# A change to a kernel

A Trainium2 kernel in raw Bass. Each change is traced through the code before it is run; then its result is given, and at the end why.

## The inputs

From the reference program:

~~~python
kernel_name = 'mk_xattn_ffn_d1_seqx_r8_817af8'
~~~

The reference program's inputs, by name, type and shape:

~~~text
x: float32 [8, 256, 128]
ctx_1024: float32 [8, 256, 128]
L0_xattn_Wi_w: float32 [8, 384]
L0_xattn_Wi_b: float32 [8]
L0_xattn_Wf_w: float32 [8, 384]
L0_xattn_Wf_b: float32 [8]
L0_xattn_gn_w: float32 [128]
L0_xattn_gn_b: float32 [128]
L0_ffn_router_w: float32 [128, 8]
L0_ffn_w1: float32 [8, 128, 128]
L0_ffn_w2: float32 [8, 128, 128]
L0_ffn_shared_gate_up: float32 [128, 256]
L0_ffn_shared_down: float32 [128, 128]
L0_ffn_shared_gate_w: float32 [128, 1]
~~~

## The kernel

This version passes the check below. Parts that the changes do not touch are left out, as marked.

~~~python
import numpy as np
from contextlib import ExitStack
import concourse.bass as bass
from concourse import mybir
B, S, D = 8, 256, 128
H, HD = 8, 16
E = 8
P = 128
C = 64
NT = B * S // P
TPB = S // P
NC = S // C
VW = HD + 1
HW = H * VW
BH = B * H
GRP = 4
NG = NT // GRP
HB = B // 2
HR = HB * H
EPS = 1e-5
NEG = -1e30
K_ID, K_BLK, K_TRI, K_IOTA, K_ONE, K_EPS, K_HALF = 0, 128, 136, 200, 208, 209, 210
K_MASK = K_HALF + 16
K_COLS = K_MASK + H * VW
def xattn_moe(nc, x_d, ctx_d, wi_d, wf_d, bi_d, bf_d, gnw_d, gnb_d, router_d, gate_d, w1_d, w2_d, gu_d,
# ... lines 26 to 29 left out
    with ctx:
# ... lines 31 to 35 left out
        sel = sb("sel", [64, E + 1, P], f16)
        xs = sb("xs", [P, NT, D])
# ... lines 38 to 53 left out
        w1 = sb("w1", [P, E + 2, D])
        w12 = sb("w12", [P, 2, E + 2, D], f16)
        w2 = sb("w2", [P, E + 1, D])
        wr = sb("wr", [P, E + 1])
        wr2 = sb("wr2", [P, 2, E + 1], f16)
        st1 = sb("st1", [P, NT, 6])
# ... lines 60 to 69 left out
        mm = sb("mm", [BH, S])
# ... lines 71 to 78 left out
        mb = sb("mb", [P, 2, TPB, H, C])
# ... lines 80 to 88 left out
        sq = sb("sq", [P, TPB * H, HD])
        vs = sb("vs", [P, TPB * H])
        ve = sb("ve", [P, TPB * H])
        rstd = sb("rstd", [P, TPB * H])
# ... lines 93 to 124 left out
        neghalf = const[:, K_HALF:K_HALF + 16]
        bank = [ctx.enter_context(nc.psum_tensor(f"bank{i}", [P, 512], f32)) for i in range(8)]
# ... lines 127 to 131 left out
        consts_in, gatew_in, gn_in, ffn_in = sem("consts_in"), sem("gatew_in"), sem("gn_in"), sem("ffn_in")
        x_in = [sem(f"x_in{g}") for g in range(NG)]
        ctx_in = [sem(f"ctx_in{g}") for g in range(NG)]
        m_out, m_in, q_in, out_done = sem("m_out"), [sem("m_in0"), sem("m_in1")], \
# ... lines 136 to 138 left out
        qT_done, kT_done, qT_hi, kT_hi, qT_lo, kT_lo = (sem(n) for n in (
            "qT_done", "kT_done", "qT_hi", "kT_hi", "qT_lo", "kT_lo"))
        qT_copied = sem("qT_copied")
# ... lines 142 to 145 left out
        m_ready, negR_ready, md_ready, fac_ready = sem("m_ready"), sem("negR_ready"), sem("md_ready"), \
            sem("fac_ready")
        tokT_done, tok_ready = sem("tokT_done"), sem("tok_ready")
        w1_hi, w1_lo = sem("w1_hi"), sem("w1_lo")
        dve_chain, pool_chain = sem("dve_chain"), sem("pool_chain")
        expo0_ready = sem("expo0_ready")
        kw_ready, expo_ready, decay_ready, xg_ready = sem("kw_ready"), sem("expo_ready"), \
            sem("decay_ready"), sem("xg_ready")
        scores_done, ct_ready, ct_hi, ct_lo = sem("scores_done"), sem("ct_ready"), sem("ct_hi"), sem("ct_lo")
        state_done, cst_ready, intra_done, inter_done, y_ready = sem("state_done"), sem("cst_ready"), \
            sem("intra_done"), sem("inter_done"), sem("y_ready")
        vc_ready, back_copied, cT_hi = sem("vc_ready"), sem("back_copied"), sem("cT_hi")
        yw_ready, sq_ready, ve_ready, rstd_ready = sem("yw_ready"), sem("sq_ready"), sem("ve_ready"), \
            sem("rstd_ready")
# ... lines 160 to 174 left out
        def store(sp, b):
            sp.wait_ge(ob_ready, b + 1)
            sp.dma_start(o_v[:, b * TPB:(b + 1) * TPB, :], ob[:, b % 2]).then_inc(out_done[b % 2], 16)
        def normalise(dve, g):
            dve.wait_ge(rstd1_ready, g + 1)
            for t in range(g * GRP, (g + 1) * GRP):
# ... lines 181 to 186 stand in the diff
                tok[:, T_G + t, b, :].rearrange("p (h o) -> p h o", o=1).to_broadcast([P, H, C]), ALU.add)
        def minus_m(eng, k, ts):
            ddf = dd[:, k, ts].rearrange("p t h i -> p (t h i)")
            return eng.tensor_tensor(ddf, ddf, mb[:, k, ts].rearrange("p t h i -> p (t h i)"), ALU.subtract)
        def ct_low(eng, k):
            return eng.tensor_tensor(
                ct2[:, k, 1].rearrange("p t h i -> p (t h i)"), ct[:, k].rearrange("p t h i -> p (t h i)"),
                ct2[:, k, 0].rearrange("p t h i -> p (t h i)"), ALU.subtract)
# ... lines 195 to 197 left out
        def _(sp):
            def tiles(g):
                a = g * GRP
                sp.dma_start(xs[:, a:a + GRP, :], x_v[:, a:a + GRP, :]).then_inc(x_in[g], 16)
                sp.dma_start(cx[:, a:a + GRP, :], c_v[:, a:a + GRP, :]).then_inc(ctx_in[g], 16)
            tiles(0)
            sp.dma_start(const[:, :], const_d).then_inc(consts_in, 16)
            tiles(1)
            sp.dma_start(wg[0:H, :], wi_d).then_inc(gatew_in, 16)
            sp.dma_start(wg[H:2 * H, :], wf_d).then_inc(gatew_in, 16)
            sp.dma_start(bi[:, :], bi_d).then_inc(gatew_in, 16)
            sp.dma_start(bf[:, :], bf_d).then_inc(gatew_in, 16)
            tiles(2)
# ... lines 211 to 223 stand in the diff
                sp.wait_ge(qT_hi, g + 1)
                sp.wait_ge(qT_lo, g + 1)
                if b >= 2:
                    sp.wait_ge(scores_done, TPB * (b - 1))
                for h in range(H):
# ... lines 229 to 260 stand in the diff
            for b in range(B - 2, B):
                store(sp, b)
            for k in range(2):
                sp.wait_ge(out_done[k], 16 * (B // 2))
        @block.gpsimd
        def _(pool):
            G = nc.gpsimd
            G.memset(v2[:, 0, :, :, HD:VW], 1.0).then_inc(ones_set, 1)
            G.memset(v2[:, 1, :, :, HD:VW], 0.0).then_inc(ones_set, 1)
            G.memset(wk[:, :, :], 0.0).then_inc(ones_set, 1)
            G.memset(wq[:, 0:C], 0.0).then_inc(ones_set, 1)
            G.memset(ti[0:C, 0, :, :], 0.0).then_inc(ones_set, 1)
            G.memset(cT2[:, :], 0.0).then_inc(ones_set, 1)
            G.memset(qblk[:, 1].rearrange("p a h s -> p (a h s)").bitcast(f32), 0.0).then_inc(zeros_set, 1)
            pool.wait_ge(consts_in, 16)
            def inverse_root(g):
                pool.wait_ge(var1_ready, g + 1)
                s = slice(g * GRP, (g + 1) * GRP)
                G.tensor_tensor(rs1[:, s], ve1[:, s], neghalf[:, 0:GRP], ALU.pow).then_inc(rstd1_ready, 1)
            def values_low(g):
                pool.wait_ge(v_hi, g + 1)
                a = slice(g * GRP, (g + 1) * GRP)
                G.tensor_tensor(v2[:, 1, a, :, 0:HD], vc[:, a].rearrange("p t (h d) -> p t h d", h=H),
                                v2[:, 0, a, :, 0:HD], ALU.subtract).then_inc(v_lo, 1)
            def masked_g(b):
                if b >= 2:
                    pool.wait_ge(ct_ready, TPB * (b - 1))
                if b == HB:
                    pool.wait_ge(tok_ready, 2)
                for t in range(TPB if b >= 1 else 1):
                    ins = mask_tile(G, b, t)
                ins.then_inc(pool_chain, 1)
            def exponent(b):
                k = b % 2
                pool.wait_ge(pool_chain, b + 1)
                pool.wait_ge(m_in[k], 32 * (b // 2 + 1))
                minus_m(G, k, slice(0, TPB if b >= 1 else 1)).then_inc(expo_ready, 1)
            def weighted_values(b):
                k = b % 2
                pool.wait_ge(vc_ready, b * TPB // GRP + 1)
                if b >= 2:
                    pool.wait_ge(state_done, b - 1)
                for v in range(4):
                    a = b * TPB + (1 if v == 3 else 0)
                    G.tensor_tensor(
                        kw[:, k, v, :, 0:HD], vc[:, a].rearrange("p (h d) -> p h d", h=H),
                        tok[:, T_WK + v, b, :].rearrange("p (h o) -> p h o", o=1).to_broadcast([P, H, HD]),
                        ALU.mult)
                G.tensor_copy(kw[:, k, :, :, HD], tok[:, T_WK:T_WK + 4, b, :]).then_inc(kw_ready, 1)
            def residual_bias(b):
                if b >= 2:
                    pool.wait_ge(x2_ready, b - 1)
                for t in range(TPB):
                    ins = G.tensor_tensor(xg[:, b % 2, t], xs[:, b * TPB + t], gnb[:, :], ALU.add)
                ins.then_inc(xg_ready, 1)
            def times_weight(b):
                pool.wait_ge(y_ready, b + 1)
                if b >= 1:
                    pool.wait_ge(x2_ready, b)
# ... lines 320 to 326 stand in the diff
                pool.wait_ge(back_copied, b + 1)
                G.tensor_tensor(ob[:, b % 2], ob[:, b % 2], x2[:, b % 2], ALU.add).then_inc(ob_ready, 1)
# ... lines 329 to 361 stand in the diff
                finish(b)
        @block.scalar
        def _(act):
            A = nc.scalar
            A.preload_act_table_set("natural_log_exp_and_others")
            def values_high(g):
                act.wait_ge(vc_ready, g + 1)
                a = slice(g * GRP, (g + 1) * GRP)
                A.copy(v2[:, 0, a, :, 0:HD], vc[:, a].rearrange("p t (h d) -> p t h d", h=H)).then_inc(v_hi, 1)
            def ctx_high(g):
                s = slice(g * GRP * P, (g + 1) * GRP * P)
                act.wait_ge(kT_done, g + 1)
                A.copy(kT2[:, 0, s], CBANK[g][:, :]).then_inc(kT_hi, 1)
            def q_high(g):
# ... lines 376 to 381 stand in the diff
                act.wait_ge(gatew_in, 64)
                act.wait_ge(gateT_done, hf + 1)
                A.activation(absf[r, :], bank[6][r, S:2 * S], ACT.Abs, bias=bf[r, :]).then_inc(abs_ready, 1)
                act.wait_ge(abs_ready, hf + 1)
                A.activation(ef[r, :], absf[r, :], ACT.Exp, scale=-1.0).then_inc(act_chain, 1)
                act.wait_ge(act_chain, hf + 1)
                A.activation(lf[r, :], ef[r, :], ACT.Ln, bias=one[r, :]).then_inc(ln_ready, 1)
            def factors(hf):
                r = slice(hf * HR, (hf + 1) * HR)
                act.wait_ge(negR_ready, hf + 1)
                for n in range(NC - 1):
                    A.activation(wk[r, n, 0:(n + 1) * C], gg[r, 0:(n + 1) * C], ACT.Exp,
                                 bias=negR[r, n:n + 1])
                    A.activation(wq[r, (n + 1) * C:(n + 2) * C], mm[r, (n + 1) * C:(n + 2) * C],
                                 ACT.Exp, bias=mm[r, (n + 1) * C - 1:(n + 1) * C], scale=-1.0)
                act.wait_ge(md_ready, hf + 1)
                A.activation(em[r, :], md[r, :], ACT.Exp, scale=-1.0).then_inc(fac_ready, 1)
            def decay(b):
                act.wait_ge(expo_ready, b + 1)
                if b == 0:
                    act.wait_ge(expo0_ready, 1)
                f = dd[:, b % 2].rearrange("p t h i -> p (t h i)")
                A.activation(f, f, ACT.Exp).then_inc(decay_ready, 1)
            def ct_high(b):
                k = b % 2
                act.wait_ge(ct_ready, TPB * (b + 1))
                if b >= 2:
                    act.wait_ge(intra_done, TPB * (b - 1))
                A.copy(ct2[:, k, 0].rearrange("p t h i -> p (t h i)"),
                       ct[:, k].rearrange("p t h i -> p (t h i)")).then_inc(ct_hi, 1)
            def xn_high(b):
                act.wait_ge(xnT_done, b + 1)
                A.copy(xnT2[:, 0], pX[:, 0:S]).then_inc(xnT_hi, 1)
            def router_exp(b):
                act.wait_ge(lm_ready, b + 1)
                A.activation(ex[:, :, :], lm[:, :, :], ACT.Exp).then_inc(ex_ready, 1)
            def silu(b, s):
                n = HSESS * b + s
                act.wait_ge(hid_done, n + 1)
                if n >= 2:
                    act.wait_ge(hc_ready, n - 1)
                w = 2 * S if s < HSESS - 1 else S
                A.activation(hh[:, n % 2].rearrange("p e s -> p (e s)")[:, 0:w], pH[n % 2][:, 0:w],
                             ACT.Silu).then_inc(silu_ready, 1)
            ctx_high(0)
# ... lines 427 to 446 stand in the diff
            def experts_sum(b):
                act.wait_ge(down_done, HSESS * (b + 1))
                A.copy(yT[:, :], pY[:, 0:S]).then_inc(yT_ready, 1)
            def back_copy(b):
                act.wait_ge(back_done, b + 1)
# ... lines 452 to 488 stand in the diff
            experts_sum(B - 1)
            back_copy(B - 1)
        @block.tensor
        def _(pe):
            PAIR = ((0, 0), (1, 0), (0, 1))
            pe.wait_ge(consts_in, 16)
            def turn_ctx(g):
                pe.wait_ge(ctx_in[g], 16)
                for t in range(GRP):
                    ins = pe.transpose(CBANK[g][:, t * P:(t + 1) * P], cx[:, g * GRP + t], ident)
                ins.then_inc(kT_done, 1)
            def turn_q(g):
                pe.wait_ge(q_ready, g + 1)
                for t in range(GRP):
                    ins = pe.transpose(QBANK[g][:, t * P:(t + 1) * P], q[:, g * GRP + t, :], ident)
                ins.then_inc(qT_done, 1)
            def gates(g):
                pe.wait_ge(qT_lo, g + 1)
                pe.wait_ge(kT_lo, g + 1)
                for t in range(g * GRP, (g + 1) * GRP):
                    o = bank[4][:, t * 16:(t + 1) * 16]
                    s = slice(t * P, (t + 1) * P)
                    for j, src in enumerate((qT2, kT2)):
                        for i, (u, v) in enumerate(PAIR):
                            ins = pe.matmul(o, src[:, u, s], wg2[:, v, j],
                                            start=(i + j == 0), stop=(i == 2 and j == 1))
                return ins
            def turn_gates(hf):
                n = hf + 1
                pe.wait_ge(gtok_ready, n)
                for i in range(2):
                    for t in range(TPB):
                        ins = pe.transpose(bank[6][0:n * HR, (i * TPB + t) * P:(i * TPB + t + 1) * P],
                                           gtok[:, i, t, 0:n * HB].rearrange("p b h -> p (b h)"), ident)
                ins.then_inc(gateT_done, 1)
            def turn_factors(hf):
                r = slice(hf * HR, (hf + 1) * HR)
                pe.wait_ge(fac_ready, hf + 1)
                pe.wait_ge(md_ready, hf + 1)
                if hf:
                    pe.wait_ge(tok_ready, hf)
                parts = [gg[r, 0:P], gg[r, P:S], em[r, 0:P], em[r, P:S], wq[r, 0:P], wq[r, P:S],
                         wk[r, 0, 0:P], wk[r, 1, 0:P], wk[r, 2, 0:P], wk[r, 2, P:S]]
                for i, part in enumerate(parts):
                    ins = pe.transpose(bank[7][:, i * HR:(i + 1) * HR], part, ident[r, r])
                ins.then_inc(tokT_done, 1)
# ... lines 535 to 540 stand in the diff
                    for half in range(2):
                        n = 2 * t + half
                        a = b * S + n * C
                        ins = pe.matmul(pS[t][half * C:(half + 1) * C, :], kT2[:, u, a:a + C],
                                        qblk[:, k, v, :, n * C:(n + 1) * C],
                                        start=(i == 0), stop=(i == 2))
                ins.then_inc(scores_done, 1)
            def states(b):
                k = b % 2
                pe.wait_ge(kw_ready, b + 1)
                if b >= 1:
                    pe.wait_ge(y_ready, b)
                pe.matmul(pC[:, 0:3 * HW], cx[:, b * TPB], kw[:, k, 0:3].rearrange("p n h v -> p (n h v)"),
                          start=True, stop=False)
                pe.matmul(pC[:, 2 * HW:3 * HW], cx[:, b * TPB + 1], kw[:, k, 3].rearrange("p h v -> p (h v)"),
                          start=False, stop=True).then_inc(state_done, 1)
            def intra(b, t, hs):
                k = b % 2
                if t == 0 and hs[0] == 0:
                    pe.wait_ge(ct_lo, b + 1)
                    pe.wait_ge(v_lo, b * TPB // GRP + 1)
                    if b >= 1:
                        pe.wait_ge(y_ready, b)
# ... lines 564 to 573 left out
            def inter(b):
                k = b % 2
                pe.wait_ge(cst_ready, b + 1)
                for n in range(1, NC):
                    t, half = n // 2, n % 2
# ... lines 579 to 582 left out
            def xn_turn(b):
                pe.wait_ge(xn_ready, b + 1)
                pe.wait_ge(ct_ready, TPB * min(b + 2, B))
                for t in range(TPB):
                    ins = pe.transpose(pX[:, t * P:(t + 1) * P], xn[:, t], ident)
                ins.then_inc(xnT_done, 1)
            def logits(b):
                pe.wait_ge(xnT_lo, b + 1)
                for t in range(TPB):
                    s = slice(t * P, (t + 1) * P)
                    for i, (u, v) in enumerate(PAIR):
                        ins = pe.matmul(pX[:, S + t * (E + 1):S + (t + 1) * (E + 1)], xnT2[:, u, s], wr2[:, v],
                                        start=(i == 0), stop=(i == 2))
                ins.then_inc(logits_done, 1)
            def comb_turn(b):
                pe.wait_ge(comb_ready, b + 1)
                for t in range(TPB):
                    ins = pe.transpose(pX[0:E + 1, S + t * P:S + (t + 1) * P], comb[:, t], ident)
                ins.then_inc(combT_done, 1)
            def hidden(b, s):
# ... lines 603 to 612 left out
            def weights(b, s):
# ... lines 614 to 622 left out
            def down(b, s):
# ... lines 624 to 627 left out
                for j in range(2 if s < HSESS - 1 else 1):
                    e = 2 * s + j
                    ins = pe.matmul(pY[:, 0:S], w2[:, e], hc[:, n % 2, j], start=(e == 0), stop=(e == E))
# ... lines 631 to 648 left out
            gates(0)
            gates(1).then_inc(gates_done, 1)
            turn_gates(0)
            turn_q(2)
            scores(0, 0)
# ... lines 654 to 719 stand in the diff
            V = nc.vector
            chain = [0]
            def step(ins):
                chain[0] += 1
                ins.then_inc(dve_chain, 1)
                return chain[0]
            def settle(n=None):
                dve.wait_ge(dve_chain, chain[0] if n is None else n)
            def link(ins):
                step(ins)
                settle()
            def over(ap, n):
                m = ap.shape[1]
                return ap.rearrange("p (m o) -> p m o", o=1).to_broadcast([ap.shape[0], m, n])
# ... lines 734 to 751 stand in the diff
                dve.wait_ge(gates_done, hf + 1)
                src = bank[4][:, 0:2 * H * NT].rearrange("p (b t g h) -> p b t g h", b=B, t=TPB, g=2)
                bs = slice(hf * HB, (hf + 1) * HB)
                for i in range(2):
                    for t in range(TPB):
                        ins = V.tensor_copy(gtok[:, i, t, bs], src[:, bs, t, i, :])
                ins.then_inc(gtok_ready, 1)
            def gate_rows(hf):
                r = slice(hf * HR, (hf + 1) * HR)
                gi, gf = bank[6][r, 0:S], bank[6][r, S:2 * S]
                dve.wait_ge(abs_ready, hf + 1)
                dve.wait_ge(gatew_in, 64)
                link(V.tensor_scalar(mf[r, :], gf, bf[r, :], 0.0, ALU.add, ALU.min))
                dve.wait_ge(ln_ready, hf + 1)
                link(V.tensor_tensor_scan(csum[r, :], mf[r, :], lf[r, :], 0.0, ALU.add, ALU.subtract))
                link(V.scalar_tensor_tensor(gg[r, :], gi, bi[r, :], csum[r, :], ALU.add, ALU.subtract))
                V.tensor_tensor_scan(mm[r, :], gg[r, :], gg[r, :], -3e38, ALU.max, ALU.max)\
                    .then_inc(m_ready, 1)
                dve.wait_ge(m_ready, hf + 1)
                V.tensor_scalar(negR[r, :], mm[r, C - 1::C], -1.0, None, ALU.mult).then_inc(negR_ready, 1)
                V.tensor_tensor(md[r, :], csum[r, :], mm[r, :], ALU.add).then_inc(md_ready, 1)
            def token_factors(hf):
                dve.wait_ge(tokT_done, hf + 1)
                V.tensor_copy(tok[:, :, hf * HB:(hf + 1) * HB].rearrange("p i b h -> p i (b h)"),
                              bank[7][:, 0:10 * HR].rearrange("p (i r) -> p i r", i=10)).then_inc(tok_ready, 1)
                dve.wait_ge(tok_ready, hf + 1)
            def centre(g):
                dve.wait_ge(ctx_in[g], 16)
                hs, a = slice(g * GRP * H, (g + 1) * GRP * H), slice(g * GRP, (g + 1) * GRP)
                x = cx[:, a].rearrange("p t (h d) -> p (t h) d", h=H)
                link(V.tensor_reduce(vsum[:, hs], x, AX.X, ALU.add))
# ... lines 783 to 818 stand in the diff
                dve.wait_ge(scores_done, TPB * b + t + 1)
                V.scalar_tensor_tensor(ct[:, k, t].rearrange("p h i -> p (h i)"), pS[t][:, :],
                                       HD ** -0.5, dd[:, k, t].rearrange("p h i -> p (h i)"),
                                       ALU.mult, ALU.mult).then_inc(ct_ready, 1)
            def states(b):
                dve.wait_ge(state_done, b + 1)
                if b >= 2:
                    dve.wait_ge(inter_done, b - 1)
                V.tensor_tensor(cst[:, b % 2].rearrange("p n h v -> p n (h v)"),
                                pC[:, 0:3 * HW].rearrange("p (n m) -> p n m", n=3),
                                mask.rearrange("p (o m) -> p o m", o=1).to_broadcast([P, 3, HW]),
                                ALU.mult).then_inc(cst_ready, 1)
            def sums(b):
                dve.wait_ge(inter_done, b + 1)
                step(V.tensor_tensor(ti[C:P, 0], pC[C:P, 0:HW].rearrange("p (h v) -> p h v", h=H),
                                     over(tok[C:P, T_WQ, b, :], VW), ALU.mult))
                link(V.tensor_tensor(ti[:, 1], pC[:, HW:2 * HW].rearrange("p (h v) -> p h v", h=H),
                                     over(tok[:, T_WQ + 1, b, :], VW), ALU.mult))
                dve.wait_ge(intra_done, TPB * (b + 1))
                V.tensor_tensor(y[:, :].rearrange("p t h v -> p (t h v)"), pP[:, 0:2 * HW],
                                ti[:, :].rearrange("p t h v -> p (t h v)"), ALU.add).then_inc(y_ready, 1)
            def variance(b):
                dve.wait_ge(sq_ready, b + 1)
                link(V.tensor_reduce(vs[:, :], sq[:, :, :], AX.X, ALU.add))
                V.scalar_tensor_tensor(ve[:, :], vs[:, :], 1.0 / HD, den2[:, :, :].rearrange("p t h -> p (t h)"),
                                       ALU.mult, ALU.add).then_inc(ve_ready, 1)
            def group_norm(b):
                k = b % 2
                dve.wait_ge(rstd_ready, b + 1)
# ... lines 848 to 863 left out
            def layer_norm(b):
                dve.wait_ge(rs2_ready, b + 1)
                if b >= 1:
                    dve.wait_ge(xnT_done, b)
                for t in range(TPB):
                    ins = V.tensor_scalar(xn[:, t], x2[:, b % 2, t], mv2[:, t, 0:1], rs2[:, t:t + 1],
                                          ALU.subtract, ALU.mult)
                ins.then_inc(xn_ready, 1)
            def xn_low(b):
                dve.wait_ge(xnT_hi, b + 1)
                V.tensor_tensor(xnT2[:, 1], pX[:, 0:S], xnT2[:, 0], ALU.subtract).then_inc(xnT_lo, 1)
            def den_low(b):
                dve.wait_ge(y_ready, b + 1)
                return step(V.scalar_tensor_tensor(den[:, :, :], y[:, :, :, HD], -1.0,
                                                   tok[:, T_EM:T_EM + TPB, b, :], ALU.mult, ALU.max))
            def den_high(n):
                settle(n)
                return step(V.tensor_tensor(den[:, :, :], y[:, :, :, HD], den[:, :, :], ALU.max))
            def den_guard(n):
                settle(n)
                return step(V.tensor_scalar(den[:, :, :], den[:, :, :], 1e-6, None, ALU.add))
            def den_square(n):
                settle(n)
                return step(V.scalar_tensor_tensor(den2[:, :, :], den[:, :, :], EPS, den[:, :, :],
                                                   ALU.mult, ALU.mult))
            def route(f, b):
# ... lines 890 to 925 left out
            def cT_low(b):
                dve.wait_ge(cT_hi, b + 1)
                V.tensor_tensor(cT2[32:32 + E + 1, :], pX[0:E + 1, S:2 * S], cT2[0:E + 1, :], ALU.subtract)\
                    .then_inc(cT_ready, 1)
            def weigh(b, s):
# ... lines 931 to 939 left out
                else:
                    link(V.tensor_tensor(up[:, :], pH[n % 2][:, S:2 * S], hh[:, n % 2, 0], ALU.mult))
                    V.tensor_tensor(hc[:, n % 2, 0], pB[:, 0:S], up[:, :], ALU.mult).then_inc(hc_ready, 1)
            def low_half(b):
                dve.wait_ge(ct_hi, b + 1)
                if b >= 2:
                    dve.wait_ge(intra_done, TPB * (b - 1))
                ct_low(V, b % 2).then_inc(ct_lo, 1)
            for t in range(TPB):
# ... lines 949 to 995 stand in the diff
    c[:, K_ID:K_ID + P] = np.eye(P)
    c[p, K_BLK + p // HD] = 1
    c[:, K_TRI:K_TRI + C] = np.where(np.arange(C)[None, :] < (p % C)[:, None], NEG, 0)
    c[:, K_IOTA:K_IOTA + E] = np.arange(E)
    c[:, K_ONE] = 1
    c[:, K_EPS] = EPS
    c[:, K_HALF:K_HALF + 16] = -0.5
    for h in range(H):
        c[h * HD:(h + 1) * HD, K_MASK + h * VW:K_MASK + (h + 1) * VW] = HD ** -0.5
    sel = np.zeros((64, E + 1, P), np.float16)
    for e in range(E + 1):
        sel[e, e] = 1
        sel[32 + e, e] = 1
    return c, sel
def kernel(**inputs):
# ... lines 1011 to 1016 left out
    const, sel = constants()
# ... lines 1018 to 1029 left out
    args.append(nc.dram_tensor("m_scratch", (NC, BH, C), _mybir.dt.float32, kind="Internal").ap())
# ... lines 1031 to 1034 left out
~~~

## The check

Each version is built for the chip and then run in the instruction-level simulator with its race detector on. The run must end, and the outputs must be finite and agree with the reference within bounds. A version can fail by a data race, a semaphore race, a deadlock, NaN or inf, wrong values, a read of memory that it has not written, or a refusal by the build. The simulator fills memory that was never written with NaN and refuses most reads of bytes that still belong to an earlier tile.

## Change 1, to the kernel above

~~~diff
--- before.py
+++ after.py
@@ -181,6 +181,19 @@
                 ins = nc.vector.tensor_scalar(q[:, t], xs[:, t], mv1[:, t, 0:1], rs1[:, t:t + 1],
                                               ALU.subtract, ALU.mult)
             ins.then_inc(q_ready, 1)
+        def m_copy(eng, hf):
+            r = slice(hf * HR, (hf + 1) * HR)
+            eng.wait_ge(m_ready, hf + 1)
+            eng.dma_start(m_scratch[:, r, :].rearrange("n r i -> r n i"),
+                          mm[r, :].rearrange("r (n i) -> r n i", n=NC)).then_inc(m_out, 16)
+        def m_rows(eng, b):
+            if b >= 2:
+                eng.wait_ge(decay_ready, b - 1)
+            for half in range(2):
+                src = m_scratch[half::2, b * H:(b + 1) * H, :].rearrange("(o t) h i -> o t (h i)", o=1)\
+                    .to_broadcast([C, TPB, H * C])
+                eng.dma_start(mb[half * C:(half + 1) * C, b % 2].rearrange("p t h i -> p t (h i)"),
+                              src).then_inc(m_in[b % 2], 16)
         def mask_tile(eng, b, t):
             return eng.tensor_tensor(
                 dd[:, b % 2, t], tri.rearrange("p (o i) -> p o i", o=1).to_broadcast([P, H, C]),
@@ -211,13 +224,6 @@
             tiles(3)
             sp.dma_start(gnw[:, :], gnw_d).then_inc(gn_in, 16)
             sp.dma_start(gnb[:, :], gnb_d).then_inc(gn_in, 16)
-            sp.dma_start(w1[:, 0:E, :], w1_d.rearrange("e d f -> d e f")).then_inc(ffn_in, 16)
-            sp.dma_start(w1[:, E:E + 2, :], gu_d.rearrange("d (g f) -> d g f", g=2)).then_inc(ffn_in, 16)
-            sp.dma_start(w2[:, 0:E, :], w2_d.rearrange("e f d -> f e d")).then_inc(ffn_in, 16)
-            sp.dma_start(w2[:, E, :], down_d).then_inc(ffn_in, 16)
-            sp.dma_start(wr[:, 0:E], router_d).then_inc(ffn_in, 16)
-            sp.dma_start(wr[:, E:E + 1], gate_d).then_inc(ffn_in, 16)
-            sp.dma_start(sel[:, :, :], sel_d).then_inc(ffn_in, 16)
             def q_planes(b):
                 g = b * TPB // GRP
                 sp.wait_ge(zeros_set, 2)
@@ -229,32 +235,22 @@
                     r = slice(h * HD, (h + 1) * HD)
                     sp.dma_start(qblk[r, b % 2, :, h, :], qT2[r, :, b * S:(b + 1) * S])\
                         .then_inc(q_in[b % 2], 16)
-            def m_rows(b):
-                if b >= 2:
-                    sp.wait_ge(decay_ready, b - 1)
-                for half in range(2):
-                    src = m_scratch[half::2, b * H:(b + 1) * H, :].rearrange("(o t) h i -> o t (h i)", o=1)\
-                        .to_broadcast([C, TPB, H * C])
-                    sp.dma_start(mb[half * C:(half + 1) * C, b % 2].rearrange("p t h i -> p t (h i)"),
-                                 src).then_inc(m_in[b % 2], 16)
-            def m_copy(hf):
-                r = slice(hf * HR, (hf + 1) * HR)
-                sp.wait_ge(m_ready, hf + 1)
-                sp.dma_start(m_scratch[:, r, :].rearrange("n r i -> r n i"),
-                             mm[r, :].rearrange("r (n i) -> r n i", n=NC)).then_inc(m_out, 16)
             q_planes(0)
-            m_copy(0)
-            sp.wait_ge(m_out, 16)
-            m_rows(0)
-            m_rows(1)
             q_planes(1)
+            sp.dma_start(w1[:, 0:E, :], w1_d.rearrange("e d f -> d e f")).then_inc(ffn_in, 16)
+            sp.dma_start(w1[:, E:E + 2, :], gu_d.rearrange("d (g f) -> d g f", g=2)).then_inc(ffn_in, 16)
+            sp.dma_start(w2[:, 0:E, :], w2_d.rearrange("e f d -> f e d")).then_inc(ffn_in, 16)
+            sp.dma_start(w2[:, E, :], down_d).then_inc(ffn_in, 16)
+            sp.dma_start(wr[:, 0:E], router_d).then_inc(ffn_in, 16)
+            sp.dma_start(wr[:, E:E + 1], gate_d).then_inc(ffn_in, 16)
+            sp.dma_start(sel[:, :, :], sel_d).then_inc(ffn_in, 16)
             for b in range(B):
                 if b == 1:
-                    m_copy(1)
+                    m_copy(sp, 1)
                 if b + 2 < B:
                     if b + 2 == HB:
                         sp.wait_ge(m_out, 32)
-                    m_rows(b + 2)
+                    m_rows(sp, b + 2)
                     q_planes(b + 2)
                 if b >= 2:
                     store(sp, b - 2)
@@ -320,7 +316,10 @@
                 G.tensor_tensor(yw[:, :, :].rearrange("p t (h d) -> p t h d", h=H), y[:, :, :, 0:HD],
                                 gnw[:, :].rearrange("p (o h d) -> p o h d", o=1, h=H)
                                 .to_broadcast([P, TPB, H, HD]), ALU.mult).then_inc(yw_ready, 1)
-            def inverse_root2(b):
+            def head_root(b):
+                pool.wait_ge(ve_ready, b + 1)
+                G.tensor_tensor(rstd[:, :], ve[:, :], neghalf, ALU.pow).then_inc(rstd_ready, 1)
+            def token_root(b):
                 pool.wait_ge(ve2_ready, b + 1)
                 G.tensor_tensor(rs2[:, :], ve2[:, :], neghalf[:, 0:TPB], ALU.pow).then_inc(rs2_ready, 1)
             def finish(b):
@@ -329,33 +328,40 @@
             inverse_root(0)
             inverse_root(1)
             inverse_root(2)
+            pool.wait_ge(gn_in, 32)
+            residual_bias(0)
             inverse_root(3)
             pool.wait_ge(tok_ready, 1)
             masked_g(0)
             exponent(0)
             weighted_values(0)
+            values_low(0)
             masked_g(1)
-            values_low(0)
             exponent(1)
             weighted_values(1)
-            pool.wait_ge(gn_in, 32)
-            residual_bias(0)
+            times_weight(0)
+            head_root(0)
+            residual_bias(1)
             pool.wait_ge(w1_hi, 1)
             G.tensor_tensor(w12[:, 1], w1[:, :, :], w12[:, 0], ALU.subtract).then_inc(w1_lo, 1)
-            for b in range(B):
+            token_root(0)
+            masked_g(2)
+            exponent(2)
+            values_low(1)
+            weighted_values(2)
+            for b in range(1, B):
                 if b + 2 < B:
                     masked_g(b + 2)
                     exponent(b + 2)
                 times_weight(b)
                 if b + 1 < B:
                     residual_bias(b + 1)
-                pool.wait_ge(ve_ready, b + 1)
-                G.tensor_tensor(rstd[:, :], ve[:, :], neghalf, ALU.pow).then_inc(rstd_ready, 1)
+                head_root(b)
                 if b >= 2:
                     finish(b - 2)
                 if b + 2 < B:
                     weighted_values(b + 2)
-                inverse_root2(b)
+                token_root(b)
                 if b % 2 == 0 and b // 2 + 1 < NG:
                     values_low(b // 2 + 1)
             for b in range(B - 2, B):
@@ -376,6 +382,9 @@
                 s = slice(g * GRP * P, (g + 1) * GRP * P)
                 act.wait_ge(qT_done, g + 1)
                 A.copy(qT2[:, 0, s], QBANK[g][:, :]).then_inc(qT_hi, 1)
+            def q_copy(g):
+                s = slice(g * GRP * P, (g + 1) * GRP * P)
+                act.wait_ge(qT_lo, g + 1)
                 A.copy(qT[:, s], QBANK[g][:, :]).then_inc(qT_copied, 1)
             def softplus(hf):
                 r = slice(hf * HR, (hf + 1) * HR)
@@ -427,20 +436,24 @@
             q_high(0)
             ctx_high(1)
             q_high(1)
+            q_copy(0)
+            q_copy(1)
             ctx_high(2)
             softplus(0)
+            m_copy(act, 0)
+            factors(0)
+            act.wait_ge(m_out, 16)
+            m_rows(act, 0)
+            m_rows(act, 1)
             q_high(2)
-            factors(0)
-            act.wait_ge(ffn_in, 16 * 7)
-            A.copy(w12[:, 0], w1[:, :, :]).then_inc(w1_hi, 1)
+            q_copy(2)
             ctx_high(3)
-            q_high(3)
             decay(0)
             act.wait_ge(ones_set, 6)
             values_high(0)
             ct_high(0)
-            softplus(1)
             decay(1)
+            q_high(3)
             def cT_high(b):
                 act.wait_ge(combT_done, b + 1)
                 A.copy(cT2[0:E + 1, :], pX[0:E + 1, S:2 * S]).then_inc(cT_hi, 1)
@@ -452,37 +465,42 @@
                 if b >= 2:
                     act.wait_ge(out_done[b % 2], 16 * (b // 2))
                 A.copy(ob[:, b % 2].rearrange("p t d -> p (t d)"), pY[:, 0:S]).then_inc(back_copied, 1)
-            for b in range(B + 1):
+            def square(b):
+                act.wait_ge(y_ready, b + 1)
+                A.activation(sq[:, :, :], y[:, :, :, 0:HD].rearrange("p t h d -> p (t h) d"), ACT.Square)\
+                    .then_inc(sq_ready, 1)
+            square(0)
+            ct_high(1)
+            q_copy(3)
+            act.wait_ge(ffn_in, 16 * 7)
+            A.copy(w12[:, 0], w1[:, :, :]).then_inc(w1_hi, 1)
+            values_high(1)
+            softplus(1)
+            xn_high(0)
+            factors(1)
+            decay(2)
+            for b in range(1, B + 1):
                 f = b - 1
                 if f >= 1:
                     experts_sum(f - 1)
                 if b < B:
-                    act.wait_ge(y_ready, b + 1)
-                    A.activation(sq[:, :, :], y[:, :, :, 0:HD].rearrange("p t h d -> p (t h) d"), ACT.Square)\
-                        .then_inc(sq_ready, 1)
-                if b == 0:
-                    factors(1)
+                    square(b)
+                router_exp(f)
+                A.preload_act_table_set("silu_and_others")
                 if f >= 1:
                     back_copy(f - 1)
-                if f >= 0:
-                    router_exp(f)
-                    A.preload_act_table_set("silu_and_others")
-                if f >= 0:
-                    silu(f, 0)
-                    cT_high(f)
-                    silu(f, 1)
+                silu(f, 0)
+                cT_high(f)
+                silu(f, 1)
                 if b + 1 < B:
                     ct_high(b + 1)
-                if f >= 0:
-                    silu(f, 2)
+                silu(f, 2)
                 if b % 2 == 0 and b // 2 + 1 < NG:
                     values_high(b // 2 + 1)
-                if f >= 0:
-                    silu(f, 3)
-                    silu(f, 4)
-                if 1 <= b < B:
+                silu(f, 3)
+                silu(f, 4)
+                if b < B:
                     A.preload_act_table_set("natural_log_exp_and_others")
-                if b < B:
                     xn_high(b)
                 if b + 2 < B:
                     decay(b + 2)
@@ -535,6 +553,8 @@
             def scores(b, t):
                 k = b % 2
                 pe.wait_ge(q_in[k], 16 * H * (b // 2 + 1))
+                if b == 0:
+                    pe.wait_ge(qT_copied, t + 1)
                 if b >= 1:
                     pe.wait_ge(ct_ready, TPB * (b - 1) + t + 1)
                 for i, (u, v) in enumerate(PAIR):
@@ -654,66 +674,67 @@
             scores(0, 1)
             turn_factors(0)
             turn_ctx(3)
+            pe.wait_ge(qT_copied, 3)
+            states(0)
+            scores(1, 0)
+            scores(1, 1)
+            inter(0)
+            intra(0, 0, range(H))
+            intra(0, 1, range(H))
             turn_q(3)
-            pe.wait_ge(qT_lo, 3)
-            states(0)
+            states(1)
             gates(2)
             gates(3).then_inc(gates_done, 1)
             turn_gates(1)
-            inter(0)
-            intra(0, 0, range(H))
-            intra(0, 1, range(H))
-            for b in range(B + 1):
+            inter(1)
+            intra(1, 0, range(H))
+            intra(1, 1, range(H))
+            xn_turn(0)
+            turn_factors(1)
+            logits(0)
+            pe.wait_ge(w1_lo, 1)
+            pe.wait_ge(qT_copied, NG)
+            for b in range(1, B + 1):
                 f = b - 1
                 ahead = b + 1 < B
-                if b == 0:
-                    turn_factors(1)
-                if b == 1:
-                    pe.wait_ge(w1_lo, 1)
-                    pe.wait_ge(tok_ready, 2)
-                if f >= 0:
-                    hidden(f, 0)
-                    hidden(f, 1)
+                hidden(f, 0)
+                hidden(f, 1)
                 if f >= 1:
                     back(f - 1)
                 if ahead:
                     scores(b + 1, 0)
-                if f >= 0:
-                    comb_turn(f)
+                comb_turn(f)
                 if ahead:
                     states(b + 1)
-                if f >= 0:
-                    hidden(f, 2)
-                    weights(f, 0)
+                hidden(f, 2)
+                if b == 1:
+                    pe.wait_ge(tok_ready, 2)
+                weights(f, 0)
                 if ahead:
                     scores(b + 1, 1)
-                if f >= 0:
-                    weights(f, 1)
-                    down(f, 0)
-                    hidden(f, 3)
-                    weights(f, 2)
-                    down(f, 1)
-                    hidden(f, 4)
+                weights(f, 1)
+                down(f, 0)
+                hidden(f, 3)
+                weights(f, 2)
+                down(f, 1)
+                hidden(f, 4)
                 if ahead:
                     inter(b + 1)
-                if f >= 0:
-                    weights(f, 3)
-                    down(f, 2)
+                weights(f, 3)
+                down(f, 2)
                 if ahead:
                     intra(b + 1, 0, LOW)
                 if b < B:
                     xn_turn(b)
                 if ahead:
                     intra(b + 1, 0, HIGH)
-                if f >= 0:
-                    weights(f, 4)
-                    down(f, 3)
+                weights(f, 4)
+                down(f, 3)
                 if ahead:
                     intra(b + 1, 1, range(H))
                 if b < B:
                     logits(b)
-                if f >= 0:
-                    down(f, 4)
+                down(f, 4)
             back(B - 1)
         @block.vector
         def _(dve):
@@ -734,18 +755,22 @@
             def stats(g):
                 dve.wait_ge(x_in[g], 16)
                 for t in range(g * GRP, (g + 1) * GRP):
-                    step(V.bn_stats(st1[:, t], xs[:, t]))
-                settle()
+                    ins = step(V.bn_stats(st1[:, t], xs[:, t]))
+                return ins
+            def moments(g, n):
+                settle(n)
                 for t in range(g * GRP, (g + 1) * GRP):
                     step(V.bn_aggr(mv1[:, t], st1[:, t]))
                 settle()
                 s = slice(g * GRP, (g + 1) * GRP)
                 V.tensor_scalar(ve1[:, s], mv1[:, s, 1], EPS, None, ALU.add).then_inc(var1_ready, 1)
-            def low(g):
+            def ctx_low(g):
                 s = slice(g * GRP * P, (g + 1) * GRP * P)
                 dve.wait_ge(kT_hi, g + 1)
                 V.tensor_tensor(kT2[:, 1, s], CBANK[g][:, :], kT2[:, 0, s], ALU.subtract).then_inc(kT_lo, 1)
-                dve.wait_ge(qT_copied, g + 1)
+            def q_low(g):
+                s = slice(g * GRP * P, (g + 1) * GRP * P)
+                dve.wait_ge(qT_hi, g + 1)
                 V.tensor_tensor(qT2[:, 1, s], QBANK[g][:, :], qT2[:, 0, s], ALU.subtract)\
                     .then_inc(qT_lo, 1)
             def gate_tokens(hf):
@@ -783,36 +808,36 @@
                 V.scalar_tensor_tensor(vc[:, a].rearrange("p t (h d) -> p (t h) d", h=H), over(vsum[:, hs], HD),
                                        -1.0 / HD, x, ALU.mult, ALU.add).then_inc(vc_ready, 1)
             V.memset(qblk[:, 0].rearrange("p a h s -> p (a h s)").bitcast(f32), 0.0).then_inc(zeros_set, 1)
-            stats(0)
-            stats(1)
+            moments(0, stats(0))
+            moments(1, stats(1))
             normalise(dve, 0)
             normalise(dve, 1)
-            low(0)
+            ctx_low(0)
+            q_low(0)
             dve.wait_ge(wgT_done, 1)
             link(V.tensor_copy(wgT[:, :, :].rearrange("p i g -> p (i g)"), bank[5][:, 0:48]))
             step(V.tensor_copy(wgs[:, 0], wgT[:, 0]))
             link(V.tensor_tensor(wgs[:, 1], wgT[:, 1], wgT[:, 2], ALU.add))
             link(V.tensor_copy(wg2[:, 0], wgs[:, :, :]))
             V.tensor_tensor(wg2[:, 1], wgs[:, :, :], wg2[:, 0], ALU.subtract).then_inc(wg_split, 1)
-            low(1)
-            stats(2)
+            ctx_low(1)
+            q_low(1)
+            n = stats(2)
             gate_tokens(0)
+            moments(2, n)
+            ctx_low(2)
+            gate_rows(0)
+            centre(0)
             normalise(dve, 2)
-            gate_rows(0)
-            low(2)
-            stats(3)
-            normalise(dve, 3)
+            n = stats(3)
             token_factors(0)
-            link(mask_tile(V, 0, 1))
+            step(mask_tile(V, 0, 1))
+            moments(3, n)
+            q_low(2)
+            settle()
             dve.wait_ge(m_in[0], 32)
             minus_m(V, 0, slice(1, 2)).then_inc(expo0_ready, 1)
-            centre(0)
-            low(3)
-            centre(1)
-            gate_tokens(1)
-            dve.wait_ge(ffn_in, 16 * 7)
-            link(V.tensor_copy(wr2[:, 0], wr[:, :]))
-            link(V.tensor_tensor(wr2[:, 1], wr[:, :], wr2[:, 0], ALU.subtract))
+            normalise(dve, 3)
             def scores_decay(b, t):
                 k = b % 2
                 dve.wait_ge(decay_ready, b + 1)
@@ -949,47 +974,55 @@
                 scores_decay(0, t)
             low_half(0)
             states(0)
+            ctx_low(3)
+            centre(1)
+            sums(0)
+            den_square(den_guard(den_high(den_low(0))))
+            variance(0)
+            for t in range(TPB):
+                scores_decay(1, t)
+            q_low(3)
+            states(1)
+            low_half(1)
+            gate_tokens(1)
+            group_norm(0)
             gate_rows(1)
-            for b in range(B + 1):
+            layer_norm(0)
+            dve.wait_ge(ffn_in, 16 * 7)
+            link(V.tensor_copy(wr2[:, 0], wr[:, :]))
+            link(V.tensor_tensor(wr2[:, 1], wr[:, :], wr2[:, 0], ALU.subtract))
+            xn_low(0)
+            for b in range(1, B + 1):
                 f = b - 1
                 ahead = b + 1 < B
                 if b < B:
                     sums(b)
-                if f >= 0:
-                    route(f, b)
-                else:
-                    den_square(den_guard(den_high(den_low(b))))
+                route(f, b)
                 if b < B:
                     variance(b)
-                if f >= 0:
-                    cT_low(f)
-                if b == 0:
+                cT_low(f)
+                if b == 1:
                     token_factors(1)
                 if ahead:
                     scores_decay(b + 1, 0)
-                if f >= 0:
-                    weigh(f, 0)
+                weigh(f, 0)
                 if ahead:
                     scores_decay(b + 1, 1)
                     states(b + 1)
-                if f >= 0:
-                    weigh(f, 1)
+                weigh(f, 1)
                 if b < B:
                     group_norm(b)
-                if f >= 0:
-                    weigh(f, 2)
+                weigh(f, 2)
                 if ahead:
                     low_half(b + 1)
                 if b < B:
                     layer_norm(b)
-                if f >= 0:
-                    weigh(f, 3)
+                weigh(f, 3)
                 if b % 2 == 1 and b // 2 + 2 < NG:
                     centre(b // 2 + 2)
                 if b < B:
                     xn_low(b)
-                if f >= 0:
-                    weigh(f, 4)
+                weigh(f, 4)
 def constants():
     c = np.zeros((P, K_COLS), np.float32)
     p = np.arange(P)
~~~

### Trace

1. The hunks in order.
 - `m_copy` and `m_rows` become shared helpers that take an engine (m_scratch, mb, m_out, m_in).
 - SP sends the seven ffn loads after `q_planes(1)` and keeps m_copy(1) and m_rows(2..7).
 - Pool splits off `head_root` and `token_root`, and peels b=0 into its prologue.
 - Act splits `q_copy` from `q_high` (qT, qT_copied) and issues m_copy(0), m_rows(0) and m_rows(1). Square, factors(1) and xn_high(0) are peeled.
 - PE's `scores(0,t)` waits on qT_copied. turn_q(3) and gates(2..3) move after intra(0), block 1's scores, states, inter and intra precede the loop, and the tok_ready 2 wait moves to just before weights(0,0).
 - DVE splits `stats`/`moments` and `low`, and peels b=0.

2. The m path. Could act's `act.wait_ge(m_out, 16)` be met by SP's m_copy(1)? That copy needs m_ready 2, from gate_rows(1). gate_rows(1) follows scores_decay(0,t) on DVE, which waits decay_ready 1, and decay(0) stands after act's m_out wait. So m_copy(1) cannot start before the wait has passed. SP's `sp.wait_ge(m_out, 32)` counts both copies in full.

3. Does SP's m_rows(2) read m_scratch without a wait on m_out? It waits `decay_ready, b - 1` = 1, and decay(0) follows act's m_out wait. Batches 2 and 3 are rows 16..31, inside m_copy(0)'s rows 0..31. m_rows(3) waits decay_ready 2, and m_rows(4) comes after m_out 32.

4. m_in[0] takes 32 from act for b=0, then 32 from SP for b=2. SP's pair starts after decay(0), which waits expo_ready 1 and expo0_ready 1, so both minus_m readers (Pool tile 0, DVE tile 1) have passed their 32 and read mb[0]. m_in[1] is alike through decay_ready 2 and expo_ready 2. Increments from two queues never overlap. The Trainium skill's DMA page warns that two DMAs in flight on one semaphore can fill each other's count. Within a pair only the full 32 is waited for, so that warning is met. ACT may issue a plain DMA.

5. q split. `q_low(g)` waits qT_hi g+1, and `q_copy(g)` waits qT_lo g+1, so act and DVE read QBANK[g] in turns: hi, low, copy. The old qT_lo wait implied that the copy was done, and this is now lost. Which PE write relied on it? `scores(0,t)` gains `qT_copied, t + 1`, states(0) stands behind qT_copied 3, and the loop behind qT_copied NG. Reads of qT by inter(0) and inter(1) need group 0 only, covered by 3; groups up to 3 are covered by NG.

6. Aliases of CBANK, QBANK and pC, pP, pX, pH, pB, pY are in lines left out. PE now runs intra(0) before gates(3)'s kT_lo 4, while DVE runs ctx_low(3) after states(0). This would matter only if CBANK[3] were pP. Nothing printed says so, and no finding can rest on it. The same limit holds for bank 7 and the moved tok_ready 2 wait.

7. For the visible banks: bank 4's gates(2) follow states(1), which waits y_ready 1, long after gate_tokens(0). Bank 6's turn_gates(1) waits gtok_ready 2, and gate_tokens(1) follows gate_rows(0) on DVE. Bank 7's turn_factors(1) waits tok_ready 1. xn_turn(0) waits xn_ready 1, which follows gate_rows(1), which follows abs_ready 2, which on act follows q_copy(3). So even a pX that shared QBANK[3] or bank 6 would be ordered.

8. Deadlock, first stretch. Act runs softplus(0), m_copy(0), factors(0), m_out, q_high(2). qT_done 3 needs q_ready 3: DVE's normalise(2) follows moments(2) and gate_rows(0), and Pool's inverse_root(2) feeds it. token_factors(0) needs tokT_done 1: scores(0,0..1) need q_in[0] 128 and qT_copied 1, 2, already given by act; turn_factors(0) needs fac_ready 1. moments(3) then gives Pool's inverse_root(3), after which tok_ready 1, masked_g(0) and exponent(0) follow. q_low(2) follows q_high(2). No cycle here.

9. Second stretch. decay(0), scores_decay(0), ct_high(0), low_half(0), and v_lo 1 via values_low(0). decay(1) needs expo_ready 2: weighted_values(0), values_low(0) with v_hi 1 from act before decay(1), masked_g(1), m_in[1] 32. PE: states(0), scores(1), inter(0), intra(0), turn_q(3) with q_ready 4. Act's q_high(3) follows, then square(0) on y_ready 1. DVE's variance(0) gets sq_ready 1, then scores_decay(1), q_low(3), and states(1) from kw_ready 2.

10. Third stretch. ct_high(1) frees low_half(1). gates(2..3) get qT_lo 4 and kT_lo 4, and gate_tokens(1) and turn_gates(1) follow. group_norm(0) needs rstd_ready 1 from head_root(0), which Pool reaches after times_weight(0). Act passes q_copy(3), ffn_in 112, w1_hi, values_high(1) with vc_ready 2, and softplus(1). gate_rows(1) then runs. token_root(0) stands behind w1_hi 1, which precedes softplus(1). layer_norm(0), xn_turn(0), xn_high(0), factors(1), turn_factors(1), xn_low(0) and logits(0) proceed. decay(2) needs m_in[0] 64, already free on SP.

11. Loop b=1. PE reaches tok_ready 2 after comb_turn(0). DVE's token_factors(1) needs cT_low(0), which needs comb_turn(0), issued before that wait, so this does not close a cycle. masked_g(4) wants tok_ready 2 at Pool's b=2. Act's router_exp before back_copy is harmless, as the exp set is loaded at the end of each earlier trip and copy needs no particular set. b=8 uses the set loaded in b=7.

12. Reuse and coverage. y: sums(1) follows variance(0) (sq_ready 1) and group_norm(0) (rstd_ready 1, after times_weight on Pool). sq: square(1) waits y_ready 2. kw[0]: state_done 1. dd[0]: ct_ready 2. The sets ct_high 0,1,2.., decay 0..7, centre 0..3, values 0..3 and residual 0..7 are each called once.

13. The chain. `moments(2, n)` settles on the last bn_stats count, and gate_tokens does not touch dve_chain. For group 3, step(mask_tile) adds one after n, and the later `settle()` covers that mask before minus_m. wr2 is written before xn_low(0), whose xnT_lo gates logits. sel and w2 come under ffn_in 112 through w1_hi and w1_lo.

14. Forecast: nothing printed fails. The riskiest new access is act's late q_copy read of QBANK against PE's next write, closed by `pe.wait_ge(qT_copied, t + 1)`, 3 and NG. What stays open is the unseen bank map. A data race there would be the likeliest failure, so a pass is expected with that reserve.

Verdict before the run: it passes the check (chance of passing: 71 in 100).

### Result

The version passed the check.

## Why change 1 passed

A near version failed with a data race:

~~~text
PsumBankConflict: PSUM bank conflict (core 0): Activation READ(bank0) and the earlier DVE READ(bank0) both use PSUM bank 0, partitions 0-31, and nothing orders them: the earlier instruction is DVE instruction #29 and engine Activation is only synchronized with DVE instructions through #27.
Prior Instruction I-2653 : DVE TensorTensor wait:S[qT_hi]>=1 out=[dt.float16@qT2_set+2048:[[4096, 128], [1, 512]]] in=[dt.float32@bank0_set:[[512, 128], [1, 512]], dt.float16@qT2_set:[[4096, 128], [1, 512]]] op=AluOpType.subtract  update:S[qT_lo]++1
[cut]
~~~

From that version to this one:

~~~diff
--- before.py
+++ after.py
@@ -385,4 +385,5 @@
             def q_copy(g):
                 s = slice(g * GRP * P, (g + 1) * GRP * P)
+                act.wait_ge(qT_lo, g + 1)
                 A.copy(qT[:, s], QBANK[g][:, :]).then_inc(qT_copied, 1)
             def softplus(hf):
@@ -452,7 +453,6 @@
             values_high(0)
             ct_high(0)
+            decay(1)
             q_high(3)
-            q_copy(3)
-            decay(1)
             def cT_high(b):
                 act.wait_ge(combT_done, b + 1)
@@ -472,4 +472,5 @@
             square(0)
             ct_high(1)
+            q_copy(3)
             act.wait_ge(ffn_in, 16 * 7)
             A.copy(w12[:, 0], w1[:, :, :]).then_inc(w1_hi, 1)
@@ -555,5 +556,4 @@
                 if b == 0:
                     pe.wait_ge(qT_copied, t + 1)
-                    pe.wait_ge(qT_lo, t + 1)
                 if b >= 1:
                     pe.wait_ge(ct_ready, TPB * (b - 1) + t + 1)
@@ -675,5 +675,4 @@
             turn_factors(0)
             turn_ctx(3)
-            pe.wait_ge(qT_lo, 3)
             pe.wait_ge(qT_copied, 3)
             states(0)
~~~

The easiest break was the split of the query copy. `q_high(g)`, `q_low(g)` and `q_copy(g)` all read `QBANK[g]`, two on Activation and one on DVE. Before the change the `low` helper waited for `qT_copied`, so DVE read last. Now DVE waits only for `qT_hi`, and `q_copy` holds `act.wait_ge(qT_lo, g + 1)`, so the turns are high, low, copy.

The near version lacked that line. Its message names the pair: a DVE TensorTensor waiting `qT_hi`>=1 and updating `qT_lo`, which is `q_low(0)`, against an Activation read of bank0, likely `q_copy(0)`. Activation was synchronized with DVE only through #27, and the reader is #29. The deciding rule is in the Trainium skill's PSUM page and in the message: two engines on one bank and 32-partition quadrant collide, reads against reads included.

The added wait also forces a move. `q_low(3)` stands on DVE after `scores_decay(1, t)`, which waits for `decay(1)`, and after `variance(0)`, which waits for `square(0)`. A `q_copy(3)` left ahead of `decay(1)` would then close a cycle (not run). The passing version puts it after `square(0)` and `ct_high(1)`.

On a chip. No chip run of this version is shown, and a pass in the simulator leaves that open.

The trace in hindsight. The forecast was right. Step 5 decided it: it states the turns "hi, low, copy" and quotes the `qT_lo` wait in `q_copy`. It does not say why two reads need an order; the near run shows that. Step 14 put the riskiest pair as `q_copy` against PE's next write, while the near run broke on `q_copy` against `q_low`. Step 6 rested on the left-out bank map, and step 5's `inter` reads on a partly left-out body. The pass settles the open doubt about bank aliases for the simulator only.

To carry over. When a PSUM evacuation is split into several reads on Activation and DVE, check that a semaphore orders each pair of reads by the two engines of the same bank and quadrant, and that the new wait does not stand ahead of work its signaller needs.
